# A change to a kernel

A Trainium2 kernel in Tile. Each change is traced through the code before it is run; then its result is given, and at the end why.

## The inputs

From the reference program:

~~~python
kernel_name = 'mk_seq_postln_d2_jaxref_r4_d88a14'
~~~

The reference program's inputs, by name, type and shape:

~~~text
L0_attn_x: float32 [4, 2048, 256]
L0_attn_Wq: float32 [256, 256]
L0_attn_bq: float32 [256]
L0_attn_Wk: float32 [256, 256]
L0_attn_bk: float32 [256]
L0_attn_Wv: float32 [256, 256]
L0_attn_bv: float32 [256]
L0_attn_Wo: float32 [256, 256]
L0_attn_bo: float32 [256]
L0_attn_orf: float32 [64, 16]
L0_ffn_w_gate: float32 [704, 256]
L0_ffn_w_up: float32 [704, 256]
L0_ffn_w_down: float32 [256, 704]
L1_attn_wq: float32 [256, 256]
L1_attn_wk_a: float32 [64, 256]
L1_attn_wk_b: float32 [256, 64]
L1_attn_wv_a: float32 [64, 256]
L1_attn_wv_b: float32 [256, 64]
L1_attn_wo: float32 [256, 256]
L1_ffn_w_router: float32 [256, 8]
L1_ffn_wi: float32 [8, 256, 1024]
L1_ffn_wo: float32 [8, 1024, 256]
~~~

## The kernel

This version passes the check below. Parts that the changes do not touch are left out, as marked.

~~~python
import math
from contextlib import ExitStack
import numpy as np
import concourse.bass as bass
import concourse.tile as tile
from concourse import bass_utils, mybir
from concourse.bass import ds, ts
from concourse._compat import with_exitstack
F32 = mybir.dt.float32
F16 = mybir.dt.float16
BF16 = mybir.dt.bfloat16
I32 = mybir.dt.int32
U16 = mybir.dt.uint16
AF = mybir.ActivationFunctionType
ALU = mybir.AluOpType
AX = mybir.AxisListType
PSUM = bass.MemoryType.PSUM
DRAM = bass.MemoryType.DRAM
P = 128
NB = 4
S = 2048
D = 256
NH = 16
HD = 16
CH = 512
NC = NB * S // CH
CPB = S // CH
TT = CH // P
MF = 64
FI = 704
LAT = 64
KR = 64
SW = 64.0
SF = 256.0
SH = 64.0
EPS_PHI = 1e-6
LN_EPS = 1e-5
NE = 8
CAP = 160
HC = 80
NS = 16
STAG, FILL, LIVE = 4, 2, 4
R_P2, R_POST, R_W, R_MOE = 0.46, 0.06, 0.14, 0.3
NFF = 1024
class K:
    pass
class Background:
    def __init__(self):
        self.jobs = []
    def add(self, gen, rate):
        self.jobs.append([gen, rate, 0.0])
    def step(self, job):
        try:
            next(job[0])
        except StopIteration:
            self.jobs.remove(job)
    def advance(self):
        for job in list(self.jobs):
            job[2] += job[1]
            while job[2] >= 1.0 and job in self.jobs:
                self.step(job)
                job[2] -= 1.0
    def finish(self, gen=None):
        for job in list(self.jobs):
            while job in self.jobs and (gen is None or job[0] is gen):
                self.step(job)
def run_all(gen):
    for _ in gen:
        pass
def split_psum(k, ps, hi, lo, scale):
    nc = k.nc
    nc.scalar.activation(hi, ps, AF.Copy, scale=scale)
    nc.vector.scalar_tensor_tensor(lo, ps, scale, hi, ALU.mult, ALU.subtract)
def split_sbuf(k, src, hi, lo):
    nc = k.nc
    nc.vector.tensor_copy(hi, src)
    nc.vector.tensor_tensor(lo, src, hi, ALU.subtract)
def layernorm(k, s, x, n, np_=P):
    nc = k.nc
    st = k.small.tile([P, 4, 6], F32, name="ln_st")
    mv = k.small.tile([P, 4, 2], F32, name="ln_mv")
    ve = k.small.tile([P, 4], F32, name="ln_ve")
    y = k.small.tile([P, 4], F32, name="ln_y")
    a = k.small.tile([P, 4], F32, name="ln_a")
# ... lines 85 to 97 left out
def fp4(k, x, t, n, hi, lo, scale, clamp, hi2=None, pool_sub=False):
# ... lines 99 to 101 left out
    sm = lambda name, dt=F32: k.small.tile([P, 96], dt, name=name)[:, : t * nb]
# ... lines 103 to 109 left out
    xn = k.w4.tile([P, t * n], F32, name="q_xn", tag="w4")
# ... lines 111 to 119 left out
    m16 = k.w2.tile([P, t * n], BF16, name="q_m", tag="w2")
# ... lines 121 to 126 left out
    q = k.w2.tile([P, t * n], F16, name="q_q", tag="w2")
# ... lines 128 to 132 left out
def weight_T(k, w, o, i, dst, rot=False):
# ... lines 134 to 137 left out
    nat = k.w2.tile([P, ot, i], F32, name="w_nat", tag="w2")
    nc.sync.dma_start(nat[:op], w.rearrange("(t p) i -> p t i", p=op))
    for kt in range((i + P - 1) // P):
        ps = k.bgps.tile([P, 512], F32, name="w_ps", tag="bg")
# ... lines 142 to 153 left out
def setup_consts(k):
    nc, cp = k.nc, k.cp
    k.ident = cp.tile([P, P], F32, name="ident")
    nc.sync.dma_start(k.ident[:], k.c_f32[:, 0:P])
    k.nb = cp.tile([P, 4, 32], F32, name="nb")
    nc.sync.dma_start(k.nb[:], k.c_f32[:, 192 + NE :].rearrange("p (n r) -> p n r", r=32))
    k.zero16 = cp.tile([P, 260], F16, name="zero16")
    nc.gpsimd.memset(k.zero16[:], 0.0)
    k.ident_col = cp.tile([P, 1], F32, name="ones_col")
    nc.gpsimd.memset(k.ident_col[:], 1.0)
    k.mhalf = cp.tile([P, 4], F32, name="mhalf")
    nc.gpsimd.memset(k.mhalf[:], -0.5)
    k.b64 = cp.tile([P, 2, 2], F32, name="b64")
    k.b1 = cp.tile([P, 2, 2], F32, name="b1")
# ... lines 168 to 170 left out
    k.bv_bc = cp.tile([P, D], F32, name="bv_bc")
    nc.sync.dma_start(k.bv_bc[:], k.bv.unsqueeze(0).to_broadcast([P, D]))
def setup_l0(k):
    nc, cp = k.nc, k.cp
    k.wT = {}
    for n, w in (("k", k.Wk), ("v", k.Wv), ("q", k.Wq)):
        t = cp.tile([P, 2, 2, D], F16, name="wT_" + n)
        weight_T(k, w, D, D, lambda kt, hl, t=t: t[:, kt, hl, :])
        k.wT[n] = t
        yield
    on = k.w2.tile([P, HD], F32, name="orf_nat", tag="w2")
    nc.sync.dma_start(on[:MF], k.orf)
    ps = k.bgps.tile([P, 512], F32, name="orf_ps", tag="bg")
    nc.tensor.transpose(ps[:HD, :MF], on[:MF, :], k.ident[:MF, :MF])
    ohl = k.small.tile([P, 2, MF], F16, name="orf_hl", bufs=1)
    split_psum(k, ps[:HD, :MF], ohl[:HD, 0, :], ohl[:HD, 1, :], 2.0)
    k.phiW = cp.tile([P, P], F16, name="phiW")
# ... lines 188 to 196 left out
def setup_l0b(k):
    nc, cp = k.nc, k.cp
    t = cp.tile([P, 2, 2, D], F16, name="wT_o")
# ... lines 200 to 202 left out
    bo = k.small.tile([1, D], F32, name="bo_f", bufs=1)
    bhl = k.small.tile([1, 2, D], F16, name="bo_hl", bufs=1)
# ... lines 205 to 207 left out
    k.bo2 = cp.tile([2, D], F16, name="bo2")
    for hl in range(2):
        nc.sync.dma_start(k.bo2[hl : hl + 1, :], bhl[:, hl, :])
    k.one2 = cp.tile([2, P], F16, name="one2")
    nc.vector.memset(k.one2[:], 1.0)
    yield
def setup_ffn(k):
    nc, cp = k.nc, k.cp
    k.wgu = cp.tile([P, 4, 2 * FI], F16, name="wgu")
    for r0 in range(0, 11, 4):
        r1 = min(r0 + 4, 11)
        n = r1 - r0
        nat = k.w4.tile([P, 4, D], F32, name="wg_nat", tag="w4")
# ... lines 221 to 229 left out
        hq = k.w4.tile([P, 4, 2, D], F16, name="wg_hq", tag="w4")
# ... lines 231 to 235 left out
    k.wdA = cp.tile([P, 11, D], F16, name="wdA")
    k.wdB = cp.tile([P, 6, D], F16, name="wdB")
    for r in range(2):
        nat = k.w4.tile([P, FI], F32, name="wd_nat", tag="w4")
        nc.sync.dma_start(nat[:], k.w_down[r * P : (r + 1) * P, :])
        hh = k.w4.tile([P, 2 * FI], F16, name="wd_hh", tag="w4")
        ll = k.w2.tile([P, 768], F16, name="wd_ll", tag="w2")
# ... lines 243 to 248 left out
def setup_l1(k):
    nc, cp = k.nc, k.cp
    k.rot = k.w2.tile([P, 2, D], F32, name="rot", tag="w2")
    nc.sync.dma_start(k.rot[:], k.c_rot.rearrange("(t p) o -> p t o", p=P))
    t = cp.tile([P, 2, 2, D], F16, name="wT_q1")
    weight_T(k, k.wq1, D, D, lambda kt, hl: t[:, kt, hl, :], rot=True)
    k.wT["q1"] = t
    lt = cp.tile([P, 2, 2, P], F16, name="wT_lat")
    k.wT["lat"] = lt
    wb = cp.tile([P, 2, D], F16, name="wT_b")
# ... lines 259 to 263 left out
    vb = k.w2.tile([P, 2, D], F16, name="vb_tmp", tag="w2")
# ... lines 265 to 267 left out
    to = cp.tile([P, 2, 2, D], F16, name="wT_o1")
    weight_T(k, k.wo1, D, D, lambda kt, hl: to[:, kt, hl, :])
    k.wT["o1"] = to
    wr = k.small.tile([P, 2, NE], F32, name="wr_nat", bufs=1)
    nc.sync.dma_start(wr[:], k.w_router.rearrange("(t p) e -> p t e", p=P))
    k.wr = cp.tile([P, 2, 2, NE], F16, name="wr")
    nc.vector.tensor_scalar(wr[:], wr[:], SW, None, ALU.mult)
    for kt in range(2):
        split_sbuf(k, wr[:, kt], k.wr[:, kt, 0], k.wr[:, kt, 1])
    k.mask = cp.tile([P, 2, NH], F32, name="mask")
    nc.sync.dma_start(k.mask[:], k.c_f32[:, P + 32 : P + 64].rearrange("p (t h) -> p t h", t=2))
    yield
def minus_ones(k, b):
    m16 = k.w2.tile([P, CH], F16, name="m16", tag="w2")
    k.nc.gpsimd.memset(m16[:], -1.0)
    k.nc.sync.dma_start(
        k.d_k1[b].rearrange("c a r j t -> (c a) r j t")[:, 48:KR].rearrange("c r j t -> (r j) c t"),
        m16[:].unsqueeze(1).to_broadcast([P, 2 * CPB, CH]),
    )
def load_split_T(k, c):
    nc = k.nc
    xt = k.a4.tile([P, TT, D], F32, name="x_t", tag="a4")
    nc.sync.dma_start(xt[:], k.x[c * CH : (c + 1) * CH, :].rearrange("(t p) f -> p t f", p=P))
    return split_T(k, xt, k.a4, "a4")
def split_T(k, xt, pool, tag):
    nc = k.nc
    xs = pool.tile([P, TT, 2, D], F16, name="x_s", tag=tag)
    nc.vector.tensor_copy(xs[:, :, 0, :], xt[:])
    nc.vector.tensor_tensor(xs[:, :, 1, :], xt[:], xs[:, :, 0, :], ALU.subtract)
    xT = pool.tile([P, TT, 4, P], F16, name="x_T", tag=tag)
    nc.sync.dma_start(xT[:].rearrange("p t n q -> p (t n) q"), xs[:].rearrange("p t s d -> p (t s d)"), transpose=True)
    return xT
PAIRS = ((0, 0), (0, 1), (1, 0))
def proj_T(k, ps, w, m, xT):
    nc = k.nc
    n = 0
    for kt in range(2):
        for wl, xl in ((0, 0), (0, 1), (1, 0)):
            nc.tensor.matmul(ps, w[:, kt, wl, m * P : (m + 1) * P], xT[:, :, xl * 2 + kt, :], start=n == 0, stop=n == 5)
            n += 1
def proj_tok(k, ps, w, xT, t, extra=False):
    nc = k.nc
    n = 0
    for kt in range(2):
        for xl, wl in ((0, 0), (0, 1), (1, 0)):
            nc.tensor.matmul(ps, xT[:, t, xl * 2 + kt, :], w[:, kt, wl, :], start=n == 0, stop=n == 5 and not extra)
            n += 1
def load_phi(k, c, side, dst):
    nc = k.nc
    nc.sync.dma_start(
        dst[:96].rearrange("r (j m) t -> r j (m t)", m=2),
        k.d_ph[c].rearrange("s q j f -> (s q) j f")[:, :, side * 2 * CH : (side + 1) * 2 * CH],
    )
    nc.sync.dma_start(
        dst[96:100].rearrange("r n t -> r (n t)"), k.d_nm[c][:, side * 16 : (side + 1) * 16, :].rearrange("s (a n) t -> s a (n t)", a=2)
    )
def p1_chunk(k, c):
# ... lines 325 to 331 left out
    hl = k.a8.tile([P, 2, 4, CH], F16, name="p_hl", tag="a8")
    for n, side in enumerate("kq"):
        for m in range(2):
            ps = k.p1ps.tile([P, 512], F32, name="p_ps", tag="p1")
            proj_T(k, ps[:], k.wT[side], m, xT)
            bi, i = 1 - n, 2 * n + m
            sq = k.a2.tile([P, CH], F32, name="p_sq", tag="a2")
# ... lines 339 to 345 left out
    nps = k.p1ps.tile([P, 512], F32, name="n_ps", tag="p1")
    for i in range(4):
        nc.tensor.matmul(nps[:32, :], k.nb[:, i, :], sqs[i][:], start=i == 0, stop=i == 3)
    nhl = k.a2.tile([32, 2, CH], F16, name="n_hl", tag="a2")
# ... lines 350 to 352 left out
    for t in range(TT):
        ps = k.p1ps.tile([P, 512], F32, name="v_ps", tag="p1")
# ... lines 355 to 362 left out
    ks = k.a8.tile([100, 8, CH], F16, name="k_s", tag="a8")
    load_phi(k, c, 0, ks)
    yield
    for t in range(TT):
        pk = k.phk[t % 2]
        for g in range(2):
            ps = k.p1ps.tile([P, 512], F32, name="pk_ps", tag="p1")
# ... lines 370 to 380 left out
def p1_end(k, b):
    nc = k.nc
    kv = k.a2.tile([P, 4, 65], F32, name="kv_s", tag="a2")
    nc.vector.tensor_copy(kv[:], k.kvps[:, : 4 * 65].rearrange("p (g m) -> p g m", m=65))
    e = k.small.tile([P, 4], F32, name="kv_e")
    nc.vector.tensor_scalar(e[:], kv[:, :, MF], EPS_PHI, None, ALU.mult)
    kt = k.a2.tile([P, 4, MF], F32, name="kv_t", tag="a2")
    nc.vector.tensor_tensor(kt[:], kv[:, :, 0:MF], e[:].unsqueeze(2).to_broadcast([P, 4, MF]), ALU.add)
    c1 = k.small.tile([P, 4], F32, name="kv_c")
# ... lines 390 to 392 left out
    cc = k.ccs[b]
# ... lines 394 to 398 left out
    ps = k.p1ps.tile([P, 512], F32, name="kvT_ps", tag="p1")
# ... lines 400 to 409 left out
def score_rows(k, dst, hl, parts):
    for seg, x in enumerate(parts):
        k.nc.sync.dma_start(
            dst[:, seg * 16 : seg * 16 + 16].rearrange("a d (j m) t -> a (d j) (m t)", m=2), hl[:, x].rearrange("p m t -> p (m t)")
        )
def p2_chunk(k, c):
# ... lines 416 to 419 left out
    qs = k.w8.tile([100, 8, CH], F16, name="q_s", tag="w8")
    load_phi(k, c, 1, qs)
    xt = k.w4.tile([P, TT, D], F32, name="x_t2", tag="w4")
    nc.sync.dma_start(xt[:], k.x[c * CH : (c + 1) * CH, :].rearrange("(t p) f -> p t f", p=P))
    yield
    kvb, cc = k.kvbs[b], k.ccs[b]
    dd = k.d_den[c]
    nums = []
    for m in range(2):
        ph = []
        for j in range(4):
            ps = k.bgps.tile([P, 512], F32, name="pq_ps", tag="bg")
            nc.tensor.matmul(ps[:], k.phiW[:100, :], qs[:, 2 * j + m, :], start=True, stop=True)
            e = k.w2.tile([P, CH], F32, name="phq", tag="w2")
# ... lines 434 to 437 left out
        for x in range(2):
            ps = k.bgps.tile([P, 512], F32, name="nd_ps", tag="bg")
            for j in range(4):
                nc.tensor.matmul(ps[j * 32 : j * 32 + 32, :], kvb[:, 4 * m + j, x * 32 : x * 32 + 32], ph[j][:], start=True, stop=True)
            o = k.w2.tile([P, CH], F32, name="nd", tag="w2")
            nc.scalar.activation(o[:], ps[:], AF.Identity, bias=cc[:, x, m : m + 1])
            out.append(o)
        nc.sync.dma_start(dd[8 * m : 8 * m + 8, :], out[1][0:P:16, :])
        nums.append(out[0])
        yield
    oT = k.w4.tile([P, 2, 2, CH], F16, name="o_T", tag="w4")
    normalise(k, dd, k.d_rden[c], nums, oT)
    yield
    s = k.w4.tile([P, TT, D], F32, name="s1", tag="w4")
    for t in range(TT):
        ps = k.bgps.tile([P, 512], F32, name="wo_ps", tag="bg")
# ... lines 454 to 457 left out
    x1 = k.w4.tile([P, TT, D], F32, name="x1", tag="w4")
    layernorm(k, s, x1, TT)
    yield
    xq = k.w4.tile([P, TT, 2, D], F16, name="xq", tag="w4")
    v = xq[:].rearrange("p t s (e b) -> p t s e b", e=16)
    xqT = k.w4.tile([P, TT, 4, P], F16, name="xqT", tag="w4")
# ... lines 464 to 466 left out
    s2 = k.w4.tile([P, TT, D], F32, name="s2", tag="w4")
    HF = FI // 2
    for t in range(TT):
        hn = k.w4.tile([P, FI], F32, name="h_n", tag="w4")
        for h in range(2):
            pss = []
            for u in range(2):
                ps = k.bgps.tile([P, 512], F32, name="gu_ps", tag="bg")
# ... lines 475 to 482 left out
                pss.append(ps)
            th = k.w2.tile([P, HF], F32, name="th", tag="w2")
            nc.scalar.activation(th[:], pss[0][:, :HF], AF.Tanh, scale=0.5 / SF)
            nc.vector.scalar_tensor_tensor(th[:], th[:], 1.0, pss[0][:, :HF], ALU.add, ALU.mult)
            nc.vector.scalar_tensor_tensor(hn[:, h * HF : (h + 1) * HF], pss[1][:, :HF], SH / (2 * SF * SF), th[:], ALU.mult, ALU.mult)
        yield
        hq = k.w4.tile([P, 2 * FI], F16, name="hq", tag="w4")
        v = hq[:].rearrange("p (s e b) -> p s e b", s=2, e=16)
        fp4(k, hn[:].unsqueeze(1), 1, FI, v[:, 0:1], v[:, 1:2], 1.0, 1e-12 * SH, pool_sub=True)
        hqT = k.w4.tile([P, 11, P], F16, name="hqT", tag="w4")
        nc.sync.dma_start(hqT[:], hq[:], transpose=True)
        yield
        ps = k.bgps.tile([P, 512], F32, name="dn_ps", tag="bg")
# ... lines 496 to 502 left out
    x2 = k.w4.tile([P, TT, D], F32, name="x2", tag="w4")
# ... lines 504 to 508 left out
    hl = k.w4.tile([P, 2, 2, CH], F16, name="q1_hl", tag="w4")
    for m in range(2):
        ps = k.bgps.tile([P, 512], F32, name="q1_ps", tag="bg")
# ... lines 512 to 515 left out
    aq = k.w2.tile([P, 2, CH], F16, name="aq", tag="w2")
    nc.vector.tensor_scalar(aq[:].bitcast(U16), hl[:, 0].bitcast(U16), 0x7FFF, None, ALU.bitwise_and)
    nc.sync.dma_start(k.d_aq[c], aq[:])
    ps = k.bgps.tile([P, 512], F32, name="lat_ps", tag="bg")
    proj_T(k, ps[:], k.wT["lat"], 0, x2T)
    lat = k.w2.tile([P, 2, CH], F16, name="lat", tag="w2")
# ... lines 522 to 524 left out
    hl = k.w4.tile([P, 2, 2, CH], F16, name="k1_hl", tag="w4")
    for m in range(2):
        ps = k.bgps.tile([P, 512], F32, name="k1_ps", tag="bg")
# ... lines 528 to 533 left out
    v1 = k.wv.tile([P, TT, NH, 17], F32, name="v1_t")
    nc.gpsimd.memset(v1[:, :, :, HD : HD + 1], 1.0)
    for t in range(TT):
        ps = k.bgps.tile([P, 512], F32, name="v1_ps", tag="bg")
# ... lines 538 to 544 left out
def normalise(k, den, rden, nums, oT, pool=None, least=None):
    nc = k.nc
    dc = k.small.tile([P, 64], F32, name="den_c")
    nc.sync.dma_start(dc[:], den.rearrange("h (s t) -> h s t", t=64))
    rc = k.small.tile([P, 64], F32, name="den_r")
# ... lines 550 to 555 left out
    for m in range(2):
        rb = (pool or k.w2).tile([P, CH], F32, name="den_b", tag="p2" if pool else "w2")
# ... lines 558 to 561 left out
def p2_end(k, b):
    nc = k.nc
    km = k.small.tile([P, 2], F32, name="km")
    nc.vector.tensor_reduce(km[:], k.kmx[b % 2][:], AX.X, ALU.max)
    kb = k.small.tile([P, 2, NH], F16, name="kmb")
    nc.vector.tensor_tensor(kb[:], k.mask[:], km[:].unsqueeze(2).to_broadcast([P, 2, NH]), ALU.mult)
    for c in range(CPB):
        aq = k.w2.tile([P, 2, CH], F16, name="aq_r", tag="w2")
        nc.sync.dma_start(aq[:], k.d_aq[b * CPB + c])
        ps = k.bgps.tile([P, 512], F32, name="m_ps", tag="bg")
        for m in range(2):
            nc.tensor.matmul(ps[:NH, :], kb[:, m, :], aq[:, m, :], start=m == 0, stop=m == 1)
        mr = k.small.tile([NH, CH], F16, name="m_row", bufs=2)
        nc.vector.tensor_scalar(mr[:], ps[:NH, :], 1.0 / 16.0, 60000.0, ALU.mult, ALU.min)
        for a in range(2):
            nc.sync.dma_start(
                k.d_q1[b * CPB + c][a, 48:KR].rearrange("r j t -> j r t"), mr[a * 8 : a * 8 + 8, :].unsqueeze(1).to_broadcast([8, KR - 48, CH])
            )
        yield
def attention(k, b, advance):
    nc = k.nc
    pend = []
    def av(job):
        kb, hg, vt, pts = job
        for h in range(4):
            nc.tensor.matmul(
                k.ops[h * 32 : h * 32 + 17, :], vt[:, kb, h, :], pts[h // 2][:, (h % 2) * 512 : (h % 2) * 512 + 512],
                start=kb == 0, stop=kb == 15,
            )
    kvts = {}
    def load_kv(hg):
        kt = k.kst.tile([P, CPB, 2, CH], F16, name="k_st")
        nc.sync.dma_start(
            kt[:].rearrange("p c j t -> p c (j t)"), k.d_k1[b][:, :, :, 2 * hg : 2 * hg + 2, :].rearrange("c a r j t -> (a r) c (j t)")
        )
        vt = k.vst.tile([P, 16, 4, 17], F32, name="v_st")
        nc.sync.dma_start(
            vt[:].rearrange("p t h d -> p t (h d)"), k.d_v1[b][:, hg * 68 : (hg + 1) * 68].rearrange("(t p) d -> p t d", p=P)
        )
        return kt, vt
    qts = {}
    def load_q(qc):
        qt = k.qst.tile([P, 8, CH], F16, name="q_st")
        nc.sync.dma_start(qt[:], k.d_q1[b * CPB + qc].rearrange("a r j t -> (a r) j t"))
        qts[qc] = qt
    load_q(0)
    kv = load_kv(0)
    for qc in range(CPB):
        c = b * CPB + qc
        if qc + 1 < CPB:
            load_q(qc + 1)
        qt = qts.pop(qc)
        for hg in range(4):
            kt, vt = kv
            if qc + 1 < CPB or hg < 3:
                kv = load_kv((hg + 1) % 4)
            for kb in range(16):
                pts = []
                for hp in range(2):
                    st = k.stps.tile([P, 1024], F32, name="st")
                    for a in range(2):
                        nc.tensor.matmul(
                            st[:, a * 512 : (a + 1) * 512], kt[a * 64 : a * 64 + KR, kb // TT, hp, kb % TT * P : (kb % TT + 1) * P],
                            qt[a * 64 : a * 64 + KR, 2 * hg + hp, :], start=True, stop=True,
                        )
                    p = k.pt.tile([P, 1024], F32, name="p_t")
                    nc.scalar.activation(p[:], st[:], AF.Exp, scale=0.25 / 256.0)
                    pts.append(p)
                if pend:
                    av(pend.pop())
                    if kb == 0:
                        evac(k, *done)
                pend.append((kb, hg, vt, pts))
                done = (c, hg)
                advance()
    av(pend.pop())
    evac(k, *done)
def evac(k, c, hg):
    nc = k.nc
    o = k.p2.tile([P, CH], F32, name="o_sb", tag="p2")
    nc.vector.tensor_copy(o[:], k.ops[:])
    nc.sync.dma_start(k.d_o1[c][4 * hg : 4 * hg + 4].rearrange("h r t -> (h r) t"), o[:])
    if hg == 3:
        k.bg.add(post_chunk(k, c, True), R_POST)
def post_chunk(k, c, normal):
    nc = k.nc
    oT = k.p4.tile([P, 2, 2, CH], F16, name="o1_T", tag="p4")
    nums = []
    for m in range(2):
        o = k.p2.tile([P, CH], F32, name="o1_n", tag="p2")
# ... lines 652 to 655 left out
    if normal:
        g = k.small.tile([P, 2, 64], F32, name="ok")
# ... lines 658 to 661 left out
    x2 = k.p4.tile([P, TT, D], F32, name="x2_r", tag="p4")
    nc.sync.dma_start(x2[:], k.d_x2[c].rearrange("(t p) f -> p t f", p=P))
    s = k.p4.tile([P, TT, D], F32, name="s3", tag="p4")
    for t in range(TT):
        ps = k.bgps.tile([P, 512], F32, name="wo1_ps", tag="bg")
# ... lines 667 to 669 left out
    x3 = k.p4.tile([P, TT, D], F32, name="x3", tag="p4")
# ... lines 671 to 673 left out
    x4 = k.p4.tile([P, TT, D], F32, name="x4", tag="p4")
# ... lines 675 to 678 left out
    ps = k.bgps.tile([P, 512], F32, name="rt_ps", tag="bg")
# ... lines 680 to 683 left out
def moe_weights(k):
    nc = k.nc
    for e in range(NE):
        for n, src in enumerate((k.wi[e].rearrange("(t p) f -> t p f", p=P), k.wo[e].rearrange("(n t p) d -> n p t d", p=P, n=2))):
            for h in range(2):
                w = k.w4.tile([P, NFF], F32, name="e_w", tag="w4")
# ... lines 690 to 693 left out
                hl = k.w4.tile([P, 2, NFF], F16, name="e_hl", tag="w4")
# ... lines 695 to 698 left out
def moe_route(k, g):
    nc, mp = k.nc, k.mp
    G = 32
    c_slot = mp.tile([P, HC, NS], F16, name="c_slot")
    nc.sync.dma_start(c_slot[:], k.c_f16[:, 832 : 832 + HC * NS].rearrange("p (a t) -> p a t", t=NS))
    carry = mp.tile([P, 512], F16, name="carry")
    nc.sync.dma_start(carry[:], k.c_f16[:, 320:832])
    lg = k.lg[:, g * G : (g + 1) * G, :]
    mx = mp.tile([P, G], F32, name="r_mx")
    nc.vector.tensor_reduce(mx[:], lg, AX.X, ALU.max)
    pr = mp.tile([P, G, NE], F32, name="r_pr")
# ... lines 710 to 717 left out
    gate = mp.tile([P, 2, G], F32, name="r_gate")
    idx = mp.tile([P, 2, G], F32, name="r_idx")
    oh = mp.tile([P, NE, 2, G], F16, name="r_oh")
    eq = mp.tile([P, G, NE], F32, name="r_eq")
# ... lines 722 to 732 left out
    KT = 2 * G
    vals = mp.tile([P, 6, KT], F16, name="r_vals")
    gt = mp.tile([P, 2, KT], F32, name="r_gt")
# ... lines 736 to 739 left out
    for i in range(2):
        nc.gpsimd.tensor_tensor(gt[:, i], gf if i == 0 else gt[:, 0], vals[:, 2 + i], ALU.subtract)
        nc.gpsimd.tensor_scalar(gt[:, i], gt[:, i], 2048.0, 0.0, ALU.mult, ALU.add)
        nc.gpsimd.tensor_copy(vals[:, 3 + i], gt[:, i])
    psA = k.mps.tile([P, 512], F32, name="r_psA", tag=k.mtag)
    psB = k.mps.tile([P, 512], F32, name="r_psB", tag=k.mtag)
    ohf = oh[:].rearrange("p e k t -> p (e k t)")
    nc.tensor.matmul(psB[:], k.c16[:, P : 2 * P], ohf, start=True, stop=True)
    nc.tensor.matmul(psA[:], k.c16[:, 0:P], ohf, start=True, stop=True)
    cum = mp.tile([P, NE, KT], F32, name="r_cum")
    cumf = cum[:].rearrange("p e k -> p (e k)")
    nc.vector.tensor_tensor_scan(cumf, carry[:], psB[:], 0.0, ALU.mult, ALU.add)
    nc.vector.tensor_tensor(cumf, cumf, psB[:], ALU.subtract)
    nc.vector.tensor_tensor(cumf, psA[:], cumf, ALU.add)
    nc.vector.tensor_tensor(cumf, cumf, ohf, ALU.mult)
    pos = mp.tile([P, KT], F32, name="r_pos")
    nc.vector.tensor_reduce(pos[:], cum[:].rearrange("p e k -> p k e"), AX.X, ALU.add)
# ... lines 757 to 759 left out
    half = mp.tile([P, KT], F32, name="r_half")
    nval = mp.tile([P, 2, G], F32, name="r_nval")
    nvf = nval[:].rearrange("p k t -> p (k t)")
    eh = mp.tile([P, KT], F32, name="r_eh")
    eh16, pos16 = (mp.tile([P, KT], F16, name="r_" + n) for n in ("eh16", "pos16"))
# ... lines 765 to 769 left out
    sf = mp.tile([P, KT], F32, name="r_slot")
# ... lines 771 to 776 left out
    both = mp.tile([P, G], F32, name="r_both")
# ... lines 778 to 780 left out
    ps = k.mps.tile([P, 512], F32, name="r_ps", tag=k.mtag)
    for t0 in range(0, KT, NS):
        t = slice(t0, t0 + NS)
        A = mp.tile([P, HC, NS], F16, name="r_A", bufs=2)
        nc.vector.tensor_tensor(A[:], c_slot[:], pos16[:, t].unsqueeze(1).to_broadcast([P, HC, NS]), ALU.is_equal)
        o16 = mp.tile([P, 16, NS], F16, name="r_o16", bufs=2)
        nc.vector.tensor_tensor(o16[:], c_slot[:, 0:16, :], eh16[:, t].unsqueeze(1).to_broadcast([P, 16, NS]), ALU.is_equal)
        B = mp.tile([P, 6, 16, NS], F16, name="r_B", bufs=2)
# ... lines 789 to 796 left out
    st = mp.tile([HC, 6, 16], F32, name="r_st")
    nc.vector.tensor_copy(st[:], ps[:HC, :96].rearrange("p (v h) -> p v h", h=16))
    f = mp.tile([HC, 3, 16], F32, name="r_f")
# ... lines 800 to 812 left out
def gather(k, dst, src, idx, rows):
    k.nc.gpsimd.indirect_dma_start(
        out=dst, out_offset=None, in_=src, in_offset=bass.IndirectOffsetOnAxis(ap=idx, axis=0), bounds_check=rows - 1, oob_is_err=False
    )
def scatter(k, idx, src):
    k.nc.gpsimd.indirect_dma_start(
        out=k.out, out_offset=bass.IndirectOffsetOnAxis(ap=idx, axis=0), in_=src, in_offset=None, bounds_check=NB * S - 1, oob_is_err=False
    )
def moe_group(k, g, relu):
# ... lines 822 to 824 left out
    for e in range(NE):
        ws = []
        for n in range(2):
            w = k.mw.tile([P, 2, 2 * NFF], F16, name="e_w16", tag="e_w")
# ... lines 829 to 832 left out
        xg = k.mx.tile([HC, 2, D], F32, name="x_slots")
        for h in range(2):
            gather(k, xg[:, h, :], k.d_x3[g], ii[:, 0, 2 * e + h : 2 * e + h + 1], 2 * S)
        xs = k.mt.tile([HC, 2, 2, D], F16, name="xe_s")
        nc.vector.tensor_copy(xs[:, :, 0], xg[:])
        nc.vector.tensor_tensor(xs[:, :, 1], xg[:], xs[:, :, 0], ALU.subtract)
        xT = k.mt.tile([P, 2, 4, HC], F16, name="xe_T")
        nc.sync.dma_start(xT[:].rearrange("p h n q -> p (h n) q"), xs[:].rearrange("p h s d -> p (h s d)"), transpose=True)
        yield
        hT = k.mt.tile([P, 2, 8, CAP], F16, name="h_T")
        for m0 in range(0, 8, 3):
            m1 = min(m0 + 3, 8)
            ps = k.mps.tile([P, 512], F32, name="h_ps", tag=k.mtag)
# ... lines 846 to 861 left out
        ps = k.mps.tile([P, 512], F32, name="y_ps", tag=k.mtag)
# ... lines 863 to 870 left out
        yT = k.mt.tile([P, 2, CAP], F32, name="y_T")
# ... lines 872 to 877 left out
        ps = k.mps.tile([P, 512], F32, name="yt_ps", tag=k.mtag)
# ... lines 879 to 881 left out
        yg = k.mt.tile([HC, 2, D], F32, name="y_slots")
# ... lines 883 to 886 left out
        xo = k.mt.tile([HC, 2, D], F32, name="x_o")
# ... lines 888 to 892 left out
def moe_both(k):
    nc = k.nc
    with k.tc.tile_pool(name="mb", bufs=2) as mb:
        zr = mb.tile([1, D], F32, name="zero_row", bufs=1)
# ... lines 897 to 899 left out
        for g in range(2):
            ii = k.idx[g]
            for e in range(NE):
                xg, yo, yg, xo = (mb.tile([HC, 2, D], F32, name="b_" + n) for n in ("x", "o", "y", "n"))
# ... lines 904 to 913 left out
def moe_again(k):
    with ExitStack() as es:
        pl = lambda name, bufs, **kw: es.enter_context(k.tc.tile_pool(name=name, bufs=bufs, **kw))
        k.mp, k.mw, k.mt, k.mx = pl("mp2", 1), pl("mw2", 2), pl("mt2", 2), pl("mx2", 2)
        k.mps, k.mtag = pl("mps2", 4, space=PSUM), "mps"
        for g in range(2):
            run_all(moe_group(k, g, "act"))
def natural_T(k, w, o, i, dst, rot=None):
    nc = k.nc
    ot, op, ip = (o + P - 1) // P, min(o, P), min(i, P)
    nat = k.fs.tile([P, ot, i], F32, name="f_nat", tag="f_nat")
    nc.sync.dma_start(nat[:op], w.rearrange("(t p) i -> p t i", p=op))
    for kt in range((i + P - 1) // P):
        ps = k.fps.tile([P, 512], F32, name="f_ps", tag="f_ps")
# ... lines 928 to 934 left out
def tokens_T(k, src, dst):
    nc = k.nc
    for kt in range(2):
        ps = k.fps.tile([P, 512], F32, name="f_ps", tag="f_ps")
        for t in range(TT):
            nc.tensor.transpose(ps[:, t * P : (t + 1) * P], src[:, t, kt * P : (kt + 1) * P], k.ident[:])
        nc.vector.tensor_copy(dst[:, kt, :], ps[:])
def slow_attention(k):
    nc, tc = k.nc, k.tc
    with ExitStack() as es:
        fc = es.enter_context(tc.tile_pool(name="fc", bufs=1))
        k.fs = es.enter_context(tc.tile_pool(name="fs", bufs=2))
        k.fps = es.enter_context(tc.tile_pool(name="fps", bufs=2, space=PSUM))
        rot = fc.tile([P, 2, D], F32, name="f_rot")
        nc.sync.dma_start(rot[:], k.c_rot.rearrange("(t p) o -> p t o", p=P))
        wq, wo = (fc.tile([P, 2, D], F32, name=n) for n in ("f_wq", "f_wo"))
        wa = fc.tile([P, 2, 2, LAT], F32, name="f_wa")
        wb = fc.tile([LAT, 2, D], F32, name="f_wb")
# ... lines 953 to 958 left out
        wr = fc.tile([P, 2, NE], F32, name="f_wr")
        nc.sync.dma_start(wr[:], k.w_router.rearrange("(t p) e -> p t e", p=P))
        for c in range(NC):
            b, tok = c // CPB, slice((c % CPB) * CH, (c % CPB + 1) * CH)
            x2 = k.fs.tile([P, TT, D], F32, name="f_x2")
            nc.sync.dma_start(x2[:], k.d_x2[c].rearrange("(t p) f -> p t f", p=P))
            xT = k.fs.tile([P, 2, CH], F32, name="f_xT")
            tokens_T(k, x2, xT)
            lat = k.fs.tile([LAT, 2, CH], F32, name="f_lat")
            for a in range(2):
                ps = k.fps.tile([P, 512], F32, name="f_ps", tag="f_ps")
# ... lines 970 to 972 left out
            qk = k.fs.tile([P, 4, CH], F32, name="f_qk")
            for m in range(2):
                ps = k.fps.tile([P, 512], F32, name="f_ps", tag="f_ps")
# ... lines 976 to 978 left out
                ps = k.fps.tile([P, 512], F32, name="f_ps", tag="f_ps")
# ... lines 980 to 983 left out
            v = k.fs.tile([P, TT, NH, 17], F32, name="f_v")
            nc.vector.memset(v[:], 1.0)
            for t in range(TT):
                ps = k.fps.tile([P, 512], F32, name="f_ps", tag="f_ps")
# ... lines 988 to 992 left out
        with tc.tile_pool(name="fa", bufs=1) as fa, tc.tile_pool(name="fas", bufs=1, space=PSUM) as fas:
            for b in range(NB):
                with tc.For_i(0, NH, 1) as h:
                    qk = fa.tile([HD, 2, S], F32, name="f_qk_h")
                    for n in range(2):
                        nc.sync.dma_start(qk[:, n, :], k.f_qk[b][n][ds(h, 1)].rearrange("a d t -> (a d) t"))
                    v = fa.tile([P, 16, 17], F32, name="f_v_h")
                    nc.sync.dma_start(v[:], k.f_v[b][ds(h, 1)].rearrange("a (t p) d -> p (a t) d", p=P))
                    oo = fa.tile([P, 16, HD], F32, name="f_o_h")
                    for qt in range(16):
                        sc = fas.tile([P, S], F32, name="f_sc")
# ... lines 1004 to 1008 left out
                        mx = fa.tile([P, 1], F32, name="f_mx", bufs=2)
                        nc.vector.tensor_reduce(mx[:], sc[:], AX.X, ALU.max)
                        nc.vector.tensor_scalar(mx[:], mx[:], -0.25, None, ALU.mult)
                        pr = fa.tile([P, S], F32, name="f_pr")
                        nc.scalar.activation(pr[:], sc[:], AF.Exp, bias=mx[:], scale=0.25)
                        pT = fa.tile([P, 16, P], F32, name="f_pT")
                        for n in range(4):
                            ps = k.fps.tile([P, 512], F32, name="f_ps", tag="f_ps")
# ... lines 1017 to 1020 left out
                        po = fas.tile([P, 512], F32, name="f_po")
                        for n in range(16):
                            nc.tensor.matmul(po[:, :17], pT[:, n, :], v[:, n, :], start=n == 0, stop=n == 15)
                        rd = fa.tile([P, 1], F32, name="f_rd", bufs=2)
# ... lines 1025 to 1027 left out
        for c in range(NC):
            b, o = c // CPB, (c % CPB) * CH
            ot = k.fs.tile([P, TT, D], F32, name="f_ot")
# ... lines 1031 to 1034 left out
            oT = k.fs.tile([P, 2, CH], F32, name="f_oT")
            tokens_T(k, ot, oT)
            x2 = k.fs.tile([P, TT, D], F32, name="f_x2")
            nc.sync.dma_start(x2[:], k.d_x2[c].rearrange("(t p) f -> p t f", p=P))
            s = k.fs.tile([P, TT, D], F32, name="f_s")
            for t in range(TT):
                ps = k.fps.tile([P, 512], F32, name="f_ps", tag="f_ps")
# ... lines 1042 to 1044 left out
            x3 = k.fs.tile([P, TT, D], F32, name="f_x3")
            layernorm(k, s, x3, TT)
            nc.sync.dma_start(k.d_x3[c // 8][c % 8 * CH : (c % 8 + 1) * CH, :].rearrange("(t p) f -> p t f", p=P), x3[:])
            x4 = k.fs.tile([P, TT, D], F32, name="f_x4")
            layernorm(k, x3, x4, TT)
            nc.sync.dma_start(k.out[c * CH : (c + 1) * CH, :].rearrange("(t p) f -> p t f", p=P), x4[:])
            x3T = k.fs.tile([P, 2, CH], F32, name="f_x3T")
            tokens_T(k, x3, x3T)
            ps = k.fps.tile([P, 512], F32, name="f_ps", tag="f_ps")
# ... lines 1054 to 1057 left out
def exceptions(k):
    nc = k.nc
    with k.tc.tile_pool(name="okps", bufs=1, space=PSUM) as pp:
        g = k.small.tile([P, 2], F32, name="ok_g", bufs=1)
# ... lines 1062 to 1065 left out
        ps = pp.tile([1, 2], F32, name="ok_ps")
        nc.tensor.matmul(ps[:], k.ident_col[:], g[:], start=True, stop=True)
        n = k.small.tile([1, 2], I32, name="ok_n", bufs=1)
        nc.vector.tensor_copy(n[:], ps[:])
    return [nc.values_load(n[0:1, i : i + 1], min_val=0, max_val=P) for i in range(2)]
def dram(tc, name, shape, dt):
    return tc.dram_tile(shape, dt, name=name)[:]
@with_exitstack
def kernel_body(ctx: ExitStack, tc: tile.TileContext, x, Wq, bq, Wk, bk, Wv, bv, Wo, bo, orf,
# ... lines 1075 to 1091 left out
    k.d_q1 = [dram(tc, f"d_q1_{c}", [2, KR, 8, CH], F16) for c in range(NC)]
# ... lines 1093 to 1103 left out
    k.cp = ctx.enter_context(tc.tile_pool(name="cp", bufs=1))
    k.small = ctx.enter_context(tc.tile_pool(name="small", bufs=2))
    cp = k.cp
    k.lg = cp.tile([P, NC * TT, NE], F32, name="lg")
    k.okc = cp.tile([P, NC], F32, name="okc")
    k.onec = cp.tile([P, 2], F32, name="onec")
    k.gates = [cp.tile([HC, 16], F32, name=f"gates{g}") for g in range(2)]
    k.idx = [cp.tile([HC, 3, 16], I32, name=f"idx{g}") for g in range(2)]
    k.c_iota = cp.tile([P, NE], F32, name="c_iota")
    k.c_tok = cp.tile([P, 2, 32], F16, name="c_tok")
    k.c16 = cp.tile([P, 2 * P], F16, name="c16")
    k.kvbs = [cp.tile([P, 8, 64], F32, name=f"kvb_{i}") for i in range(NB)]
    k.ccs = [cp.tile([P, 2, 2], F32, name=f"cc_{i}") for i in range(NB)]
    k.kmx = [cp.tile([P, 2, CPB], F32, name=f"kmx_{i}") for i in range(2)]
    for i in range(NB):
        nc.gpsimd.memset(k.kvbs[i][:], 0.0)
    def open_p2(es, w8, w4, w2):
        pr = lambda name, bufs: es.enter_context(tc.tile_pool(name=name, bufs=bufs, side="right"))
        k.w8, k.w4, k.w2, k.wv = pr("w8", w8), pr("w4", w4), pr("w2", w2), pr("wv", 1)
    with ExitStack() as p1:
        pl = lambda name, bufs, **kw: p1.enter_context(tc.tile_pool(name=name, bufs=bufs, **kw))
        k.a8, k.a4, k.a2, k.a1 = pl("a8", 2), pl("a4", 5), pl("a2", 5), pl("a1", 1)
        k.p1ps = pl("p1ps", 3, space=PSUM)
        kvp = pl("kvp", 1, space=PSUM)
        k.bgps = pl("bgps0", 4, space=PSUM)
        open_p2(p1, 1, 14, 10)
        k.kvps = kvp.tile([P, 512], F32, name="kvps")
        k.v0s = [k.a1.tile([P, TT, NH, 17], F32, name=f"v0_{i}") for i in range(1)]
        k.phk = [k.a1.tile([P, NH, 65], F32, name=f"phk_{i}") for i in range(2)]
# ... lines 1133 to 1146 left out
        def rest():
            for b in range(1, NB):
                for c in range(b * CPB, (b + 1) * CPB):
                    yield from p1_chunk(k, c)
                yield from p1_end(k, b)
        fill = rest()
        todo = [p2_chunk(k, c) for c in range(CPB)]
        live, age, credit = [], 0, 0.0
# ... lines 1155 to 1168 left out
    with ExitStack() as mo, ExitStack() as at, ExitStack() as p2:
        k.bgps = mo.enter_context(tc.tile_pool(name="bgps", bufs=3, space=PSUM))
        open_p2(p2, 1, 9, 10)
        k.bg = Background()
        k.p4 = at.enter_context(tc.tile_pool(name="p4", bufs=4))
        k.p2 = at.enter_context(tc.tile_pool(name="p2", bufs=3))
        k.kst = at.enter_context(tc.tile_pool(name="kst", bufs=2))
        k.vst = at.enter_context(tc.tile_pool(name="vst", bufs=2))
        k.qst = at.enter_context(tc.tile_pool(name="qst", bufs=2))
        k.pt = at.enter_context(tc.tile_pool(name="pt", bufs=4))
        k.stps = at.enter_context(tc.tile_pool(name="stps", bufs=2, space=PSUM))
        k.onep = at.enter_context(tc.tile_pool(name="onep", bufs=1, space=PSUM))
        k.ops = k.onep.tile([P, 512], F32, name="ops")
        nc.vector.memset(k.ops[:], 0.0)
        def batch(b):
            for c in range(b * CPB, (b + 1) * CPB):
                yield from p2_chunk(k, c)
            yield from p2_end(k, b)
        for b in range(NB):
# ... lines 1188 to 1194 left out
            if b == NB - 1:
                k.bg.finish(weights)
                p2.close()
                pr = lambda name, bufs: mo.enter_context(tc.tile_pool(name=name, bufs=bufs, side="right"))
# ... lines 1199 to 1204 left out
        k.bg.finish()
        at.close()
        k.mps, k.mtag = mo.enter_context(tc.tile_pool(name="mps", bufs=5, space=PSUM)), "mps"
        k.mx = mo.enter_context(tc.tile_pool(name="mx1", bufs=8))
        k.mt = mo.enter_context(tc.tile_pool(name="mt1", bufs=2))
        run_all(moe_group(k, 1, "act"))
    far, some = exceptions(k)
# ... lines 1212 to 1218 left out
_INS = ["L0_attn_x", "L0_attn_Wq", "L0_attn_bq", "L0_attn_Wk", "L0_attn_bk", "L0_attn_Wv", "L0_attn_bv", "L0_attn_Wo",
        "L0_attn_bo", "L0_attn_orf", "L0_ffn_w_gate", "L0_ffn_w_up", "L0_ffn_w_down", "L1_attn_wq", "L1_attn_wk_a",
        "L1_attn_wk_b", "L1_attn_wv_a", "L1_attn_wv_b", "L1_attn_wo", "L1_ffn_w_router", "L1_ffn_wi", "L1_ffn_wo"]
_OUTS = [((4, 2048, 256), "float32")]
# ... lines 1223 to 1251 left out
def build(inputs, debug=None):
    import concourse.bacc as _bacc
    nc = _bacc.Bacc("TRN2", target_bir_lowering=False, num_devices=1)
    arrays, args = {}, []
    for name in _INS:
        a = np.ascontiguousarray(inputs[name])
        arrays[f"in_{name}_dram"] = a
        args.append(nc.dram_tensor(f"in_{name}_dram", a.shape, mybir.dt.from_np(a.dtype), kind="ExternalInput").ap())
    for name, a in _constants().items():
        arrays[name] = a
        args.append(nc.dram_tensor(name, a.shape, mybir.dt.from_np(a.dtype), kind="ExternalInput").ap())
    for i, (shape, dtype) in enumerate(_OUTS):
        args.append(nc.dram_tensor(f"out_{i}_dram", shape, mybir.dt.from_np(np.dtype(dtype)), kind="ExternalOutput").ap())
    with tile.TileContext(nc, schedule_with_timeline_sim=True) as tc:
        kernel_body(tc, *args, debug=debug)
    return nc, arrays
def kernel(**inputs):
    from concourse.bass_utils import run_bass_kernel_spmd as _run
    nc, arrays = build(inputs)
    r = _run(nc, [arrays], core_ids=[0])
    got = tuple(r.results[0][f"out_{i}_dram"] for i in range(len(_OUTS)))
    return got[0]
~~~

## The check

Each version is built for the chip and then run in the instruction-level simulator with its race detector on. The run must end, and the outputs must be finite and agree with the reference within bounds. A version can fail by a data race, a semaphore race, a deadlock, NaN or inf, wrong values, a read of memory that it has not written, or a refusal by the build. The simulator fills memory that was never written with NaN and refuses most reads of bytes that still belong to an earlier tile. Tile gives a tile its slot at its first write; tiles of one tag take their slots in the order in which the code first writes them, while other ready work may be reordered; a deadlock over slots is found when the kernel is built. The race detector takes semaphore waits and drains, with what follows from them, as order. Queue order serves between TensorE's matmuls and transposes, except in the row-tile case below; on another engine it does not order a compute instruction's write after an earlier compute instruction's read, whatever the distance. It also counts as data races, when nothing orders them, two engines on one PSUM bank and 32-partition quadrant, reads included; two matmuls from different row tiles of one tiling mode into one bank and quadrant; and two Pool instructions in which different Q7 cores both read or both write the same 16 partitions, the cores being counted from each operand's start partition. A wait on an engine's compute instruction covers its earlier compute instructions. Most reads of SBUF or PSUM bytes last written under another tensor's name are refused, padding included.

## Change 1, to the kernel above

~~~diff
--- before.py
+++ after.py
@@ -39,7 +39,9 @@
 CAP = 160
 HC = 80
 NS = 16
-STAG, FILL, LIVE = 4, 2, 4
+BGB, STB, PTB = 3, 2, 4
+XHI, XLO = 'pool', 'pool'
+STAG, FILL, LIVE = 5, 3, 4
 R_P2, R_POST, R_W, R_MOE = 0.46, 0.06, 0.14, 0.3
 NFF = 1024
 class K:
@@ -288,12 +290,15 @@
     nc = k.nc
     xt = k.a4.tile([P, TT, D], F32, name="x_t", tag="a4")
     nc.sync.dma_start(xt[:], k.x[c * CH : (c + 1) * CH, :].rearrange("(t p) f -> p t f", p=P))
-    return split_T(k, xt, k.a4, "a4")
-def split_T(k, xt, pool, tag):
+    return split_T(k, xt, k.a4, "a4", XHI, XLO)
+def split_T(k, xt, pool, tag, hi="dve", lo="dve"):
     nc = k.nc
     xs = pool.tile([P, TT, 2, D], F16, name="x_s", tag=tag)
-    nc.vector.tensor_copy(xs[:, :, 0, :], xt[:])
-    nc.vector.tensor_tensor(xs[:, :, 1, :], xt[:], xs[:, :, 0, :], ALU.subtract)
+    if hi == "act":
+        nc.scalar.activation(xs[:, :, 0, :], xt[:], AF.Copy)
+    else:
+        (nc.vector if hi == "dve" else nc.gpsimd).tensor_copy(xs[:, :, 0, :], xt[:])
+    (nc.vector if lo == "dve" else nc.gpsimd).tensor_tensor(xs[:, :, 1, :], xt[:], xs[:, :, 0, :], ALU.subtract)
     xT = pool.tile([P, TT, 4, P], F16, name="x_T", tag=tag)
     nc.sync.dma_start(xT[:].rearrange("p t n q -> p (t n) q"), xs[:].rearrange("p t s d -> p (t s d)"), transpose=True)
     return xT
@@ -440,7 +445,10 @@
             for j in range(4):
                 nc.tensor.matmul(ps[j * 32 : j * 32 + 32, :], kvb[:, 4 * m + j, x * 32 : x * 32 + 32], ph[j][:], start=True, stop=True)
             o = k.w2.tile([P, CH], F32, name="nd", tag="w2")
-            nc.scalar.activation(o[:], ps[:], AF.Identity, bias=cc[:, x, m : m + 1])
+            if k.spare_act:
+                nc.vector.tensor_scalar(o[:], ps[:], cc[:, x, m : m + 1], None, ALU.add)
+            else:
+                nc.scalar.activation(o[:], ps[:], AF.Identity, bias=cc[:, x, m : m + 1])
             out.append(o)
         nc.sync.dma_start(dd[8 * m : 8 * m + 8, :], out[1][0:P:16, :])
         nums.append(out[0])
@@ -469,7 +477,7 @@
     for t in range(TT):
         hn = k.w4.tile([P, FI], F32, name="h_n", tag="w4")
         for h in range(2):
-            pss = []
+            th = k.w2.tile([P, HF], F32, name="th", tag="w2")
             for u in range(2):
                 ps = k.bgps.tile([P, 512], F32, name="gu_ps", tag="bg")
                 n = 0
@@ -480,11 +488,11 @@
                             k.wgu[:, wl * 2 + kt, u * FI + h * HF : u * FI + (h + 1) * HF], start=n == 0, stop=n == 5,
                         )
                         n += 1
-                pss.append(ps)
-            th = k.w2.tile([P, HF], F32, name="th", tag="w2")
-            nc.scalar.activation(th[:], pss[0][:, :HF], AF.Tanh, scale=0.5 / SF)
-            nc.vector.scalar_tensor_tensor(th[:], th[:], 1.0, pss[0][:, :HF], ALU.add, ALU.mult)
-            nc.vector.scalar_tensor_tensor(hn[:, h * HF : (h + 1) * HF], pss[1][:, :HF], SH / (2 * SF * SF), th[:], ALU.mult, ALU.mult)
+                if u == 0:
+                    nc.scalar.activation(th[:], ps[:, :HF], AF.Tanh, scale=0.5 / SF)
+                    nc.vector.scalar_tensor_tensor(th[:], th[:], 1.0, ps[:, :HF], ALU.add, ALU.mult)
+                else:
+                    nc.vector.scalar_tensor_tensor(hn[:, h * HF : (h + 1) * HF], ps[:, :HF], SH / (2 * SF * SF), th[:], ALU.mult, ALU.mult)
         yield
         hq = k.w4.tile([P, 2 * FI], F16, name="hq", tag="w4")
         v = hq[:].rearrange("p (s e b) -> p s e b", s=2, e=16)
@@ -741,15 +749,15 @@
         nc.gpsimd.tensor_tensor(gt[:, i], gf if i == 0 else gt[:, 0], vals[:, 2 + i], ALU.subtract)
         nc.gpsimd.tensor_scalar(gt[:, i], gt[:, i], 2048.0, 0.0, ALU.mult, ALU.add)
         nc.gpsimd.tensor_copy(vals[:, 3 + i], gt[:, i])
-    psA = k.mps.tile([P, 512], F32, name="r_psA", tag=k.mtag)
     psB = k.mps.tile([P, 512], F32, name="r_psB", tag=k.mtag)
     ohf = oh[:].rearrange("p e k t -> p (e k t)")
     nc.tensor.matmul(psB[:], k.c16[:, P : 2 * P], ohf, start=True, stop=True)
-    nc.tensor.matmul(psA[:], k.c16[:, 0:P], ohf, start=True, stop=True)
     cum = mp.tile([P, NE, KT], F32, name="r_cum")
     cumf = cum[:].rearrange("p e k -> p (e k)")
     nc.vector.tensor_tensor_scan(cumf, carry[:], psB[:], 0.0, ALU.mult, ALU.add)
     nc.vector.tensor_tensor(cumf, cumf, psB[:], ALU.subtract)
+    psA = k.mps.tile([P, 512], F32, name="r_psA", tag=k.mtag)
+    nc.tensor.matmul(psA[:], k.c16[:, 0:P], ohf, start=True, stop=True)
     nc.vector.tensor_tensor(cumf, psA[:], cumf, ALU.add)
     nc.vector.tensor_tensor(cumf, cumf, ohf, ALU.mult)
     pos = mp.tile([P, KT], F32, name="r_pos")
@@ -1120,6 +1128,7 @@
     def open_p2(es, w8, w4, w2):
         pr = lambda name, bufs: es.enter_context(tc.tile_pool(name=name, bufs=bufs, side="right"))
         k.w8, k.w4, k.w2, k.wv = pr("w8", w8), pr("w4", w4), pr("w2", w2), pr("wv", 1)
+    k.spare_act = False
     with ExitStack() as p1:
         pl = lambda name, bufs, **kw: p1.enter_context(tc.tile_pool(name=name, bufs=bufs, **kw))
         k.a8, k.a4, k.a2, k.a1 = pl("a8", 2), pl("a4", 5), pl("a2", 5), pl("a1", 1)
@@ -1167,16 +1176,17 @@
         run_all(p2_end(k, 0))
         run_all(fill)
     with ExitStack() as mo, ExitStack() as at, ExitStack() as p2:
-        k.bgps = mo.enter_context(tc.tile_pool(name="bgps", bufs=3, space=PSUM))
+        k.bgps = mo.enter_context(tc.tile_pool(name="bgps", bufs=BGB, space=PSUM))
         open_p2(p2, 1, 9, 10)
+        k.spare_act = True
         k.bg = Background()
         k.p4 = at.enter_context(tc.tile_pool(name="p4", bufs=4))
-        k.p2 = at.enter_context(tc.tile_pool(name="p2", bufs=3))
+        k.p2 = at.enter_context(tc.tile_pool(name="p2", bufs=2))
         k.kst = at.enter_context(tc.tile_pool(name="kst", bufs=2))
         k.vst = at.enter_context(tc.tile_pool(name="vst", bufs=2))
         k.qst = at.enter_context(tc.tile_pool(name="qst", bufs=2))
-        k.pt = at.enter_context(tc.tile_pool(name="pt", bufs=4))
-        k.stps = at.enter_context(tc.tile_pool(name="stps", bufs=2, space=PSUM))
+        k.pt = at.enter_context(tc.tile_pool(name="pt", bufs=PTB))
+        k.stps = at.enter_context(tc.tile_pool(name="stps", bufs=STB, space=PSUM))
         k.onep = at.enter_context(tc.tile_pool(name="onep", bufs=1, space=PSUM))
         k.ops = k.onep.tile([P, 512], F32, name="ops")
         nc.vector.memset(k.ops[:], 0.0)
@@ -1204,7 +1214,7 @@
                 k.bg.finish(nxt)
         k.bg.finish()
         at.close()
-        k.mps, k.mtag = mo.enter_context(tc.tile_pool(name="mps", bufs=5, space=PSUM)), "mps"
+        k.mps, k.mtag = mo.enter_context(tc.tile_pool(name="mps", bufs=8 - BGB, space=PSUM)), "mps"
         k.mx = mo.enter_context(tc.tile_pool(name="mx1", bufs=8))
         k.mt = mo.enter_context(tc.tile_pool(name="mt1", bufs=2))
         run_all(moe_group(k, 1, "act"))
~~~

### Trace

1. The hunks, in order:
 - Constants: `BGB, STB, PTB = 3, 2, 4`, `XHI, XLO = 'pool', 'pool'`; STAG goes from 4 to 5 and FILL from 2 to 3.
 - `load_split_T`/`split_T`: the hi copy and the lo subtract of the layer-0 input go to Pool; tiles `x_t`, `x_s` of tag a4.
 - `p2_chunk`, `nd`: under `k.spare_act` the bias add moves from ScalarE to VectorE; PSUM tag bg to SBUF tag w2.
 - Gate/up: `th` is named before the matmuls, and each `gu_ps` is consumed inside the u loop.
 - `moe_route`: `r_psA` and its matmul move below the scan and subtract.
 - `tile_mk_seq_kernel`: `spare_act` is False, then True; `bgps` uses BGB=3; `k.p2` goes from 3 to 2 buffers; `pt` is 4, `stps` 2, `mps` 8-3=5.

2. Named counts. `bgps` 3, `pt` 4, `stps` 2 and `mps` 5 equal the old literals. PSUM in the second phase is 3 banks for bgps, 2x2 for `st` ([P,1024] F32 = 4 KiB = two banks), and 1 for ops: 8 of 8. After `at.close()` it is 3+5=8. Only `k.p2` has really changed size among the pools, and SBUF shrinks by one [P,512] F32 slot, 2 KiB per partition.

3. Are the Pool operands legal? `nc.gpsimd.tensor_copy(xs[:, :, 0, :], xt[:])` reads SBUF F32 and writes SBUF F16. The subtract reads SBUF F32 and SBUF F16 and writes SBUF F16. Neither touches PSUM, which the Trainium skill denies GpSimd. Both begin at partition 0 over 128 partitions, so core k handles 16k..16k+15 in each.
 The second reads what the first wrote, in the same core's partitions, and Tile records the RAW on `x_s` besides. The transpose DMA is on sync and depends on both writers. Other callers of `split_T` get the defaults "dve","dve". The a4 first-write order stays x_t, x_s, x_T.

4. Is `nc.vector.tensor_scalar(o[:], ps[:], cc[:, x, m : m + 1], None, ALU.add)` a proper substitute? It has one PSUM tensor input, a [P,1] F32 pointer scalar in SBUF, and F32 SBUF output; x + bias is the same sum as Identity with bias. `cc` is `k.ccs[b]`, which the old activation read too. `spare_act` is set False before any generator runs and True before the batches of the second phase. Legal.

5. Gate/up, t=0, h=0. u=0: six matmuls into ps, tanh to th, then VectorE replaces th with (th+1)*ps. u=1: six matmuls into the next ps, then hn gets ps*scale*th. The old order was matmuls, matmuls, tanh, mul, mul, with the same operands. `th` is first written by the tanh, so naming it earlier takes no slot; between name and write no other w2 tile of this chunk is written. In code order each `gu_ps` is now read before the next is written. Values agree.

6. Routing. psB is written, the scan and subtract use it, then psA is written and added to cumf. `ohf` is not rewritten in the printed lines between them. The scan still sees psB and the addition psA. Two slots of a tag with more than two buffers; no new wait cycle.

7. STAG and FILL feed the left-out loop of `tile_mk_seq_kernel` that steps `todo` and `fill`. How it uses them is not visible, so no fault can rest on them. The pieces seen are `v0s`, `phk` and `kvps`, used by `fill`, one generator in program order.

8. `k.p2` with 2 slots: who uses tag "p2"?
 - `evac`: `o = k.p2.tile([P, CH], F32, name="o_sb", tag="p2")`, written by a copy, read by one DMA, then free.
 - `post_chunk`: `o = k.p2.tile([P, CH], F32, name="o1_n", tag="p2")` inside `for m in range(2)`.
 - `normalise`: `rb = (pool or k.w2).tile([P, CH], F32, name="den_b", tag="p2" if pool else "w2")`, also inside `for m in range(2)`.
 Question: can three of these be needed at once?

9. `post_chunk` by hand, c=0. `nums = []` before the loop and the loop making two `o1_n` tiles point to both numerators being collected and then handed to `normalise` as `nums`; that is how `p2_chunk` does it with `nums.append(out[0])` and `normalise(k, dd, k.d_rden[c], nums, oT)`. Lines 652 to 655, which hold the fill and the call, are left out, as are 558 to 561 of `normalise`. The tag choice "p2" under `pool`, with the `pool` argument existing at all, matches a call with `pool=k.p2`, since p2_chunk omits it.
 First writes in code order for the tag: o1_n(m=0), o1_n(m=1), den_b(m=0), den_b(m=1).

10. Slots with the old 3: o1_n(0) takes slot 0, o1_n(1) slot 1, den_b(0) slot 2. The product of nums[0] with den_b(0) into oT frees slots 0 and 2; den_b(1) takes one of them and finishes. It fits exactly.
 With 2: o1_n(0) takes slot 0, o1_n(1) slot 1. den_b(0) needs a slot for its first write. o1_n(0) is released only after its last reader, the multiplication in the m=0 trip of `normalise`, which reads den_b(0). o1_n(1) is released only after the m=1 trip, later still. den_b(0) waits for o1_n(0); o1_n(0) waits for den_b(0).

11. Could anything break the cycle? An `o_sb` release does not help: at most two slots exist and both are the numerators' once they are written. Could the den_b write come before o1_n(1)? Tiles of a tag are first written in code order, so no. Could the call use `k.p4` with tag "p2"? That would give another set of slots, but nothing printed suggests it; the tag bears the name of pool p2. A yield between loop trips would not free a tile with readers still to come.

12. Where it would show: `evac` with hg=3 adds `post_chunk` for c=0 to the background, so the cycle arises in the first batch's attention, and again for every chunk. Tile allocates at build time, so the slot deadlock would be found when the kernel is built.

13. Weighing: the Pool split, the VectorE bias, the gate/up order and the routing order all close. The one reduced resource, tag p2, holds two live numerators and needs a third for `den_b`. The call itself is in left-out lines, which leaves some doubt, but printed names and the exact fit at 3 support it. The forecast is a deadlock over slots at build.

Verdict before the run: it deadlocks (chance of passing: 8 in 100).

### Result

The version deadlocked.

~~~text
DeadlockException: Deadlock detected!
Tile v1_t_11312 (needed by I-11313, InstMemset from kernel.py::543) is waiting for a slot of tag 'v1_t' (without tag= or offset=, a tile's tag is its name) of pool 'wv' (bufs=1); all of that tag's slots are held by v1_t_9727.
Tile q_st_9942 (needed by I-9943, InstDMACopy from kernel.py::613) is waiting for a slot of tag 'q_st' (without tag= or offset=, a tile's tag is its name) of pool 'qst' (bufs=2); all of that tag's slots are held by q_st_6740, q_st_8304.
Tile q_s_11398 (needed by I-11399, InstDMACopy from kernel.py::322) is waiting for a slot of tag 'w8' of pool 'w8' (bufs=1); all of that tag's slots are held by q_s_9778.
Tile k_st_9568 (needed by I-9569, InstDMACopy from kernel.py::602) is waiting for a slot of tag 'k_st' (without tag= or offset=, a tile's tag is its name) of pool 'kst' (bufs=2); all of that tag's slots are held by k_st_8690, k_st_9163.
Tile o_sb_9181 (needed by I-9182, InstTensorCopy from kernel.py::650) is waiting for a slot of tag 'p2' of pool 'p2' (bufs=2); all of that tag's slots are held by o1_n_8750, o1_n_8752.
Tile v_st_9570 (needed by I-9571, InstDMACopy from kernel.py::606) is waiting for a slot of tag 'v_st' (without tag= or offset=, a tile's tag is its name) of pool 'vst' (bufs=2); all of that tag's slots are held by v_st_8692, v_st_9165.
Tile p_t_9240 (needed by I-9241, InstActivation from kernel.py::636) is waiting for a slot of tag 'p_t' (without tag= or offset=, a tile's tag is its name) of pool 'pt' (bufs=4); all of that tag's slots are held by p_t_9170, p_t_9175, p_t_9187, p_t_9192.
Tile st_9251 (needed by I-9252, InstMatmult from kernel.py::631) is waiting for a slot of tag 'st' (without tag= or offset=, a tile's tag is its name) of pool 'stps' (bufs=2); all of that tag's slots are held by st_9237, st_9242.
If the tiles on a line above must be live at the same time, raise bufs= for their tag or give some of them another tag.
  line 1280, in kernel: nc, arrays = build(inputs)
[cut]
~~~

## Trying a fix

Step 10 found it: pool `p2` has bufs=2, both held by numerators o1_n_8750 and o1_n_8752. The first waiter named is o_sb_9181 of `evac`, likely ahead of `den_b` in tag order. The repair tried here is to supply the third slot that change 1 removed.

~~~diff
--- before.py
+++ after.py
@@ -1182,5 +1182,5 @@
         k.bg = Background()
         k.p4 = at.enter_context(tc.tile_pool(name="p4", bufs=4))
-        k.p2 = at.enter_context(tc.tile_pool(name="p2", bufs=2))
+        k.p2 = at.enter_context(tc.tile_pool(name="p2", bufs=3))
         k.kst = at.enter_context(tc.tile_pool(name="kst", bufs=2))
         k.vst = at.enter_context(tc.tile_pool(name="vst", bufs=2))
~~~

With three slots the two numerators leave one for `o_sb`, which its store releases, and then for `den_b`, so the numerators can be released. The extra 2 KiB per partition was already there in the passing version, and no other pool grew. What remains is the left-out use of STAG and FILL and the moved Pool and VectorE work, none of which shows a fault in the printed lines. A pass is likely. Chance of passing: 92 in 100.

The patched version passed the check.

The run confirms that a third `p2` slot cures the fault; the patched version was not run on a chip. "The first waiter named is o_sb_9181" is false: the message's first waiter is `v1_t_11312`, and `o_sb_9181` is the one waiter that it names on tag `p2`. The patch gives up only the cut of `k.p2`. No hunk was tested alone.

## Why change 1 failed

The check states the rule that decides the case: tiles of one tag are first written in code order, so a short-lived tile written between two numerators and their divisor needs a free slot at its turn, which the divisor can take over once the tile is released. Lines 558 to 561, 652 to 655 and 1199 to 1204 are left out, so the readers of the numerators and the `advance` that `attention` calls are inferred; a `yield` likely stands between the numerators and `den_b`. At `R_POST` 0.06 a step comes about every 17 advances, and `evac` every 16 `kb` trips, so an `o_sb` falls there. The earlier kernel had the same lines and three slots: its third took each `o_sb` until its one DMA had read it, and then `den_b`.

On a chip. The build stops while the instructions are being ordered, so no program exists and nothing reaches a chip.

The trace in hindsight. Steps 8 and 10 decided it: tag `p2` has two slots, and both numerators stay live until a later tile of the tag is written.

Step 9 is false where it gives the tag's order as "o1_n(m=0), o1_n(m=1), den_b(m=0), den_b(m=1)". An `o_sb` from `evac` comes after the numerators, since it is the tile found waiting while they hold both slots. The `den_b` wait of step 10 is never named; with two slots it would close the same cycle, which was not run.

Steps 9 to 11 rested on left-out lines for the `normalise` call and its readers. The results settle that both numerators hold the tag at once, that the build finds the cycle, and that three slots suffice with the rest of the change in place, STAG and FILL of step 7 included.

To carry over. When `bufs` of a shared tag is lowered, walk the tag's first writes in code order, those of an interleaved generator included. At each, count the tiles whose release still waits for a later tile of the tag, and check that a slot is left for the one to be written. A short-lived tile can hand its slot to the next, so here three slots serve two numerators, each `o_sb` and then `den_b`.
